# A change to a kernel

A Trainium2 kernel in raw Bass. Each change is traced through the code before it is run; then its result is given, and at the end why.

## The inputs

The reference program's inputs, by name, type and shape:

~~~text
L0_attn_x: float32 [8, 1024, 128]
L0_attn_ln_gamma: float32 [128]
L0_attn_ln_beta: float32 [128]
L0_attn_phazor_re: float32 [128]
L0_attn_phazor_im: float32 [128]
L0_attn_phazor_init_re: float32 [128]
L0_attn_phazor_init_im: float32 [128]
L0_attn_last_conv_re: float32 [128]
L0_attn_last_conv_im: float32 [128]
L0_attn_w1: float32 [128, 512]
L0_attn_b1: float32 [512]
L0_attn_w2: float32 [512, 128]
L0_attn_b2: float32 [128]
L0_ffn_router_w: float32 [8, 128]
L0_ffn_w1: float32 [8, 256, 128]
L0_ffn_b1: float32 [8, 256]
L0_ffn_w2: float32 [8, 128, 256]
L0_ffn_b2: float32 [8, 128]
~~~

## The kernel

This version passes the check below. Parts that the changes do not touch are left out, as marked.

~~~python
import concourse.bass as bass
from concourse import mybir
from contextlib import ExitStack
BATCHES, LENGTH, D = 8, 1024, 128
FF = 512
EXPERTS, EF = 8, 256
TILE = 128
TPB = LENGTH // TILE
TOKENS = BATCHES * LENGTH
HALF = 512
FC = FF // 128
EC = EF // 128
# ... lines 13 to 18 left out
EXP_HALVINGS = 7
# ... lines 20 to 26 left out
NP = len(PAIRS)
ROW = 272
REGION = TOKENS + TILE
ZERO_TILE = NP * REGION // TILE
PACK = 11
GROUP = 4
NOWHERE = 2 * ZERO_TILE
R_RES, R_PA, R_PB, R_ID = D, 2 * D, 2 * D + 1, 2 * D + 2
EARLY_BATCHES = 6
EARLY = (EARLY_BATCHES * LENGTH - NP * (TILE - 1)) // TILE
TILES = (TOKENS + NP * (TILE - 1)) // TILE
# ... lines 38 to 44 stand in the diff
    f32r = mybir.dt.float32r
    bf16 = mybir.dt.bfloat16
    i32 = mybir.dt.int32
    u32 = mybir.dt.uint32
# ... lines 49 to 52 left out
    out_rows = out.rearrange("b t d -> (b t) d")
    ctx = ExitStack()
    with ctx, nc.allow_low_precision(reason="counts of at most 64 are whole in bf16"):
        def sb(name, shape, dt=f32):
            return ctx.enter_context(nc.sbuf_tensor(name, shape, dt))
# ... lines 58 to 74 left out
        work = sb("work", [128, 18, LENGTH])
# ... lines 76 to 135 left out
        gap = sb("gap", [128, TPB, 1])
        th = sb("th", [128, TPB, 1])
# ... lines 138 to 150 stand in the diff
        ones_f = sb("ones_f", [128, 128])
        mean_f = sb("mean_f", [128, 128])
# ... lines 153 to 156 left out
        thr = sb("thr", [NP, BATCHES * TPB])
        slot_i = sb("slot_i", [NP, TILES], i32)
        slot_n = sb("slot_n", [NP, TILES])
# ... lines 160 to 167 stand in the diff
        base_t = sb("base_t", [NP, 1])
        pair_i = sb("pair_i", [NP, 1], i32)
# ... lines 170 to 176 left out
        n_tiles = sb("n_tiles", [NP, 1])
# ... lines 178 to 182 left out
        inside = sb("inside", [NP, TILES])
        facts = sb("facts", [NP, 128])
        valid = sb("valid", [NP, 1])
        valid_b = sb("valid_b", [NP, 128])
        beyond = sb("beyond", [128, TILES])
        mask = sb("mask", [128, TILES], u32)
        table = sb("table", [128, TILES], i32)
        tin = [sb(f"tin{k}", [128, ROW]) for k in range(INS)]
# ... lines 191 to 197 stand in the diff
        def bank(name, k=1):
            return ctx.enter_context(nc.psum_tensor(name, [128, k * HALF], f32))
        turn_p = bank("turn_p", 2)
        up_p = [bank(f"up_p{k}") for k in range(3)]
        route_p = bank("route_p")
        down_p = bank("down_p", 2)
# ... lines 204 to 214 stand in the diff
        s_mw2 = sem("expert_down_weights_loaded")
        s_x = sem("x_loaded")
        s_sort = [sem(f"batch_sorted{b}") for b in range(BATCHES)]
        s_in = [sem(f"tile_loaded{k}") for k in range(INS)]
        s_rw = sem("ring_copied")
        s_put = [sem(f"tile_stored{k}") for k in range(OUTS)]
# ... lines 221 to 251 left out
        s_x1 = sem("x1_ready")
# ... lines 253 to 263 left out
        s_sc2 = sem("x2_scales")
        s_xm = sem("xm_ready")
        s_t4 = sem("xm_turned")
        s_xmt = sem("xm_t_ready")
        s_rt = sem("router_done")
        s_tv = sem("choice_order")
        s_gap = sem("gap_ready")
        s_tanh = sem("tanh_ready")
        s_chosen = sem("pairs_chosen")
        s_place = sem("places_counted")
# ... lines 274 to 277 left out
        s_pad_at = sem("pad_rows_ready")
        s_pad = sem("pads_stored")
        s_tc = sem("tile_counts_done")
        s_tn = sem("tile_numbers_ready")
        s_ts = sem("tile_sums_done")
        s_tf = sem("tile_facts_ready")
        s_tp = sem("tile_products_done")
        s_tv2 = sem("tile_table_order")
        s_table = sem("tile_table_ready")
# ... lines 287 to 294 left out
        s_o = sem("tile_result_ready")
        block = ctx.enter_context(nc.Block())
        LAST = BATCHES - 1
        def after(eng, semaphore, count):
            if count > 0:
                eng.wait_ge(semaphore, count)
# ... lines 301 to 310 left out
        def live(b):
            return 0 <= b <= LAST
        def live_tile(s):
            return 0 <= s < TILES
        def xm_of(b):
            return rows[b % ROWBUFS][:, :, 0:D]
# ... lines 317 to 338 stand in the diff
        def tile_range(stage):
            return (0, EARLY) if stage == 0 else (EARLY, TILES)
        @block.sync
        def _(sp):
            sp.dma_start(par[:, :], cols).then_inc(s_par, 16)
            sp.dma_start(batch_of(resid, 0), x_dram[0, :, :, :]).then_inc(s_x, 16)
            for dst, src in ((w1_sb, w1), (w2_sb[:, :, :], w2.rearrange("(c p) d -> p c d", p=128)),
                             (b2_rows, b2), (router_sb[:, :], router)):
                sp.dma_start(dst, src).then_inc(s_w, 16)
            sp.wait_ge(s_x, 16)
            sp.dma_start(batch_of(resid, 1), x_dram[1, :, :, :]).then_inc(s_x, 16)
            sp.dma_start(mw1_sb, mw1).then_inc(s_mw1, 16)
            sp.dma_start(tiled(mw2_sb[:, :]), mw2.rearrange("e (c p) d -> p (e c) d", p=128)).then_inc(s_mw2, 16)
            for b in range(2, BATCHES):
                sp.wait_ge(s_x, b * 16)
# ... lines 354 to 369 stand in the diff
                    n = min(GROUP, TILES - s)
                    sp.load(tile_sp[s // GROUP % 2][0:n], table[0:1, s:s + n])
                at = sp.snap(tile_sp[s // GROUP % 2][s % GROUP], min_val=0, max_val=ZERO_TILE)
                after(sp, s_o, s - INS + 1)
# ... lines 374 to 390 stand in the diff
        @block.gpsimd
        def _(pool):
            g = nc.gpsimd
            made, ordered = [0], [0]
            def link(ins):
                made[0] += 1
                ins.then_inc(s_pc, 1)
                pool.wait_ge(s_pc, made[0])
# ... lines 399 to 408 left out
            g.affine_select(out=ident[:, :], in_=ident[:, :], compare_op=ALU.not_equal, fill=1.0, base=0,
                            pattern=[[-1, 128]], channel_multiplier=1).then_inc(s_ident, 1)
# ... lines 411 to 418 left out
            def decay():
# ... lines 420 to 422 left out
                for k in range(EXP_DEGREE):
                    last = g.tensor_scalar(yk[:, k:k + 1], y, -1.0 / 2 ** EXP_HALVINGS, 1.0 / (k + 1),
# ... lines 425 to 433 left out
            def sort_constants():
# ... lines 435 to 437 left out
                for q in range(ROWBUFS):
                    g.memset(rows[q][:, :, R_ID + 1:], 0.0)
# ... lines 440 to 446 stand in the diff
                g.iota(row_i[:, :], [[TILE, TILES]], base=0, channel_multiplier=1)
                g.iota(base_i[:, :], [[0, 1]], base=0, channel_multiplier=REGION // TILE)
                link(g.iota(pair_i[:, :], [[0, 1]], base=0, channel_multiplier=1))
                link(g.affine_select(out=strict[:, :], in_=strict[:, :], compare_op=ALU.is_gt, fill=0.0, base=0,
                                     pattern=[[1, 128]], channel_multiplier=-1))
                g.tensor_copy(strict_b[:, :], strict[:, :])
                g.tensor_copy(region_b[:, 0, :], all_i[:, :])
                g.tensor_copy(region_b[:, 1, :], spill_i[:, :])
# ... lines 455 to 461 stand in the diff
            def x0_scales(b):
                pool.wait_ge(s_x0m, b + 1)
                after(pool, s_sc0, b)
# ... lines 465 to 481 left out
            def x2_scales(b):
                pool.wait_ge(s_x2m, b + 1)
                after(pool, s_xm, b)
                g.tensor_tensor(tmp[:, 6, :], mom2[:, :, 0], neg_one[:, :], ALU.mult)
                then(g.tensor_tensor(tmp[:, 7, :], mom2[:, :, 1], eps[:, :], ALU.add))
                then(g.tensor_tensor(scale2[:, :], tmp[:, 7, :], neg_half[:, 0:TPB], ALU.pow))
                g.tensor_tensor(shift2[:, :], tmp[:, 6, :], scale2[:, :], ALU.mult).then_inc(s_sc2, 1)
# ... lines 489 to 493 left out
            def sort_rows(b, tiles):
                if tiles[0] == 0:
                    pool.wait_ge(s_pos, b + 1)
                    pool.wait_ge(s_prob, b + 1)
                    pool.wait_ge(s_xm, b + 1)
                for j in tiles:
                    g.indirect_dma_start(sorted_dram, bass.IndirectOffsetOnAxis(pos[b % 2][:, j:j + 1], 0),
                                         rows[b % ROWBUFS][:, j, :], None).then_inc(s_sort[b], 16)
            def iteration(i):
# ... lines 503 to 514 stand in the diff
                    sort_rows(chosen_b, range(2, TPB))
            decay()
# ... lines 517 to 523 left out
            for i in range(LAST + 1):
                iteration(i)
# ... lines 526 to 543 stand in the diff
            a.wait_ge(s_par, 16)
            def load_table(function, k):
                s_.activation(spare_a[:, k:k + 1], par[:, BETA:BETA + 1], function)
            load_table(ACT.Silu, 0)
            def silu_act(b, c):
                for h in range(2):
                    k = b * 2 * FC + 2 * c + h
                    a.wait_ge(s_up, k + 1)
                    after(a, s_dn, b * FC + (c - 1))
                    s_.activation(half(silu[c % 2], h), up_p[k % 3][:, :], ACT.Silu, bias=b1_all[:, c:c + 1])\
                        .then_inc(s_silu, 1)
# ... lines 555 to 559 left out
            def x1_norm(b):
                a.wait_ge(s_sc1, b + 1)
                after(a, s_t3, b)
                for j in range(TPB):
                    last = s_.activation(h2[:, j, :], x1[b % 2][:, j, :], ACT.Identity, bias=shift1[:, j:j + 1],
                                         scale=scale1[:, j:j + 1])
                last.then_inc(s_h2, 1)
            def high(b):
                a.wait_ge(s_t3, b + 1)
                after(a, s_up, b * 2 * FC)
                s_.activation(h_hi[:, :], turn_p[:, :], ACT.Copy).then_inc(s_hi, 1)
            def x0_norm(b):
                a.wait_ge(s_sc0, b + 1)
                after(a, s_t1, b)
                for j in range(TPB):
                    last = s_.activation(hn[:, j, :], tile_of(resid, b, j), ACT.Identity,
                                         bias=shift0[b % 2][:, 1, j:j + 1], scale=scale0[b % 2][:, 1, j:j + 1])
                last.then_inc(s_hn, 1)
            def x0_plain_norm(b):
                after(a, s_x1, b)
                for j in range(TPB):
# ... lines 581 to 592 stand in the diff
                s_.activation(xm_t, turn_p[:, :], ACT.Copy).then_inc(s_xmt, 1)
            def probabilities(b):
                q = rows[b % ROWBUFS]
                a.wait_ge(s_gap, b + 1)
                s_.activation(th[:, :, :], gap[:, :, :], ACT.Tanh).then_inc(s_tanh, 1)
                a.wait_ge(s_tanh, b + 1)
                s_.activation(q[:, :, R_PA:R_PA + 1], th[:, :, :], ACT.Identity, bias=half_pow[:, 0:1], scale=0.5)
                s_.activation(q[:, :, R_PB:R_PB + 1], th[:, :, :], ACT.Identity, bias=half_pow[:, 0:1], scale=-0.5)\
                    .then_inc(s_prob, 1)
            def iteration(i):
                b0, b1, b2, b3, chosen_b = i - 1, i + 1, i + 2, i + 3, i - 2
# ... lines 604 to 625 left out
            def bias_diagonals():
# ... lines 627 to 631 left out
                for e in range(EXPERTS):
                    last = s_.activation(diag2[:, e * D:(e + 1) * D], ident[:, :], ACT.Copy,
                                         scale=par[:, MB2 + e:MB2 + e + 1])
                last.then_inc(s_diag, 1)
            def folded_copies():
                for k in range(4):
                    a.wait_ge(s_fold, k + 1)
                    s_.activation(half(mw1_c, k), (up_p + [route_p])[k][:, :], ACT.Copy).then_inc(s_folded, 1)
# ... lines 640 to 662 left out
            x1_norm(0)
            high(0)
# ... lines 665 to 673 stand in the diff
                s_.activation(xt[s % 2][:, :], xt_p, ACT.Identity, bias=one_col[:, :]).then_inc(s_xs, 1)
            def gelu(s):
                a.wait_ge(s_mid, s + 1)
                after(a, s_y, s - 1)
                s_.activation(hid_t[s % 2][:, :], mid_p[s % 2][:, :], ACT.Gelu).then_inc(s_gelu, 1)
            def weights(s):
                if s == 0:
                    a.wait_ge(s_table, 1)
                    a.wait_ge(s_folded, 4)
                if s == EARLY:
                    a.wait_ge(s_table, 2)
# ... lines 685 to 687 left out
                at = both_experts(a.snap(packed_a[s // GROUP % 2][s % GROUP]))
                after(a, s_mid, s - RING + 1)
                for k in range(2):
                    last = s_.activation(ring[s % RING][:, k * EF:(k + 1) * EF], mw1_c[:, bass.ds(at[k], EF)], ACT.Copy)
                last.then_inc(s_rw, 1)
            packed_a = [[a.alloc_register(f"packed_a{q}{k}") for k in range(GROUP)] for q in range(2)]
            for s in range(-3, TILES):
                if live_tile(s + 1):
                    gelu(s + 1)
                if live_tile(s + 3):
# ... lines 698 to 706 stand in the diff
                    probabilities(LAST)
        @block.tensor
        def _(pe):
            t = nc.tensor
            def turned(src, done):
                for j in range(TPB):
                    last = t.transpose(turn_p[:, j * TILE:(j + 1) * TILE], src(j), ident[:, :])
                last.then_inc(done, 1)
            def mlp_up(b, c):
                if c == 0:
                    pe.wait_ge(s_lo, b + 1)
                k = slice(c * 128, (c + 1) * 128)
                for h in range(2):
                    n = b * 2 * FC + 2 * c + h
                    after(pe, s_silu, n - 2)
                    dst = up_p[n % 3][:, :]
                    t.matmul(dst, w1_hi[:, k], half(h_lo, h), start=True, stop=False)
                    t.matmul(dst, w1_hi[:, k], half(h_hi, h), start=False, stop=False)
                    t.matmul(dst, w1_lo[:, k], half(h_hi, h), start=False, stop=True).then_inc(s_up, 1)
            def mlp_down(b, c):
                if c == 0:
                    after(pe, s_x2, b)
                    for h in range(2):
                        t.matmul(half(down_p, h), ones[:, :], b2_hi_lo[:, :], start=True, stop=False,
                                 skip_group_check=True)
                    for h in range(2):
                        t.matmul(half(down_p, h), ident[:, :], x1[b % 2][:, h * TPB // 2:(h + 1) * TPB // 2, :],
                                 start=False, stop=False, skip_group_check=True)
                pe.wait_ge(s_silu, b * 2 * FC + 2 * c + 2)
                for j in range(TPB):
                    last = t.matmul(down_p[:, j * D:(j + 1) * D], silu[c % 2][:, j * TILE:(j + 1) * TILE],
                                    w2_sb[:, c, :], start=False, stop=c == FC - 1, skip_group_check=True)
                last.then_inc(s_dn, 1)
# ... lines 740 to 752 left out
            def h2_turn(b):
# ... lines 754 to 756 left out
                after(pe, s_xmt, b - 1)
                turned(lambda j: h2[:, j, :], s_t3)
            def xm_turn(b):
# ... lines 760 to 767 stand in the diff
                after(pe, s_pos, b)
                for j in range(TPB):
                    last = t.matmul(logit_p[:, j, :], xm_t[:, j * TILE:(j + 1) * TILE], router_sb[:, :],
                                    start=True, stop=True)
                last.then_inc(s_rt, 1)
            def place(b):
                pe.wait_ge(s_chosen, b + 1)
# ... lines 775 to 785 left out
                for k in range(2):
                    last = t.matmul(place_p, ones_b[0:1, :], region_b[:, k:k + 1, :].to_broadcast([1, TPB, NP]),
                                    start=False, stop=k == 1, skip_group_check=True)
                last.then_inc(s_place, 1)
# ... lines 790 to 811 stand in the diff
                if early:
                    mlp_up(i, 0)
# ... lines 814 to 821 left out
                if live(i):
                    mlp_down(i, 0)
# ... lines 824 to 839 stand in the diff
                if live(b1):
# ... lines 841 to 850 left out
            for c in range(FC):
                last = t.matmul(down_p[:, c:c + 1], w1_sb[:, c * 128:(c + 1) * 128], par[:, BETA:BETA + 1],
                                start=True, stop=True)
            last.then_inc(s_b1raw, 1)
# ... lines 855 to 862 left out
            for k in range(2):
                pe.wait_ge(s_folded, k + 1)
                t.matmul(up_p[k][:, :], ones_f[:, :], half(diag2, k), start=True, stop=True).then_inc(s_fold, 1)
            conv_turn(0)
            h2_turn(0)
# ... lines 868 to 875 stand in the diff
                if s < 2:
                    pe.wait_ge(s_silu, BATCHES * 2 * FC)
                after(pe, s_gelu, s - 1)
                for c in range(2 * EC):
                    last = t.matmul(mid_p[s % 2][:, c * TILE:(c + 1) * TILE], ring[s % RING][:, c * 128:(c + 1) * 128],
                                    xt[s % 2][:, :], start=True, stop=True)
                last.then_inc(s_mid, 1)
            def tile_turn(s):
                pe.wait_ge(s_in[s % INS], 16 * (s // INS + 1))
                if s == 0:
                    pe.wait_ge(s_x2, BATCHES)
                after(pe, s_xs, s)
# ... lines 888 to 898 stand in the diff
            def experts_of(s):
                if s == 0:
                    pe.wait_ge(s_table, 1)
                if s == EARLY:
                    pe.wait_ge(s_table, 2)
# ... lines 904 to 909 left out
            at = {}
# ... lines 911 to 934 left out
        def _(v):
            d = nc.vector
            made, taken, ordered, chose, tabled = [0], [0], [0], [0], [0]
            def link(ins, meanwhile=None):
                made[0] += 1
                ins.then_inc(s_vc, 1)
                if meanwhile is not None:
                    meanwhile()
                v.wait_ge(s_vc, made[0])
# ... lines 944 to 949 left out
            def chain(ins):
                ins.then_inc(s_tv, 1)
                chose[0] += 1
                v.wait_ge(s_tv, chose[0])
            def chain_t(ins):
                ins.then_inc(s_tv2, 1)
                tabled[0] += 1
                v.wait_ge(s_tv2, tabled[0])
# ... lines 958 to 966 left out
            def aggregates(stats, mom, done):
# ... lines 968 to 970 left out
                last.then_inc(done, 1)
# ... lines 972 to 974 left out
            def x2_sum(b):
                v.wait_ge(s_dn, (b + 1) * FC)
                if live(b - ROWBUFS):
                    v.wait_ge(s_sort[b - ROWBUFS], 16 * TPB)
                d.tensor_tensor(x2_of(b), tiled(down_p[:, :]), batch_of(resid, b), ALU.add).then_inc(s_x2, 1)
            def x2_stats(b):
                v.wait_ge(s_x2, b + 1)
                after(v, s_sc2, b)
                moments(lambda j: x2_of(b)[:, j, :], stats2, mom2, s_x2m)
            def x1_sum(b):
# ... lines 985 to 989 left out
                d.tensor_tensor(x1[b % 2], xn, tiled(turn_p[:, :]), ALU.add).then_inc(s_x1, 1)
                v.wait_ge(s_x1, b + 1)
# ... lines 992 to 1018 left out
            def low(b):
                v.wait_ge(s_hi, b + 1)
                d.tensor_tensor(h_lo[:, :], turn_p[:, :], h_hi[:, :].bitcast(f32), ALU.subtract).then_inc(s_lo, 1)
            def wide(ap, n=EXPERTS):
                return ap.to_broadcast([128, TPB, n])
            def choose(b):
                v.wait_ge(s_rt, b + 1)
                chain(d.tensor_reduce(best[:, :, :], logit_p, AX, ALU.max))
                chain(d.tensor_tensor(scored[:, :, :], logit_p, wide(best[:, :, :]), ALU.is_equal))
                chain(d.tensor_tensor(scored[:, :, :], scored[:, :, :], wide(order[:, :, :]), ALU.mult))
                chain(d.tensor_reduce(pick1[:, :, :], scored[:, :, :], AX, ALU.max))
                chain(d.tensor_tensor(first[:, :, :], scored[:, :, :], wide(pick1[:, :, :]), ALU.is_equal))
                chain(d.scalar_tensor_tensor(out=masked[:, :, :], in0=first[:, :, :], scalar=-LARGE, in1=logit_p,
                                             op0=ALU.mult, op1=ALU.add))
                chain(d.tensor_reduce(runner[:, :, :], masked[:, :, :], AX, ALU.max))
                chain(d.tensor_tensor(scored[:, :, :], masked[:, :, :], wide(runner[:, :, :]), ALU.is_equal))
                chain(d.tensor_tensor(scored[:, :, :], scored[:, :, :], wide(order[:, :, :]), ALU.mult))
                chain(d.tensor_reduce(pick2[:, :, :], scored[:, :, :], AX, ALU.max))
                d.tensor_tensor(best[:, :, :], best[:, :, :], runner[:, :, :], ALU.subtract)
                d.tensor_tensor(first_low[:, :, :], pick1[:, :, :], pick2[:, :, :], ALU.is_gt)
                chain(d.tensor_tensor(code[:, :, :], pick1[:, :, :], pick2[:, :, :], ALU.add))
                after(v, s_tanh, b)
                d.scalar_tensor_tensor(out=gap[:, :, :], in0=first_low[:, :, :], scalar=-0.5, in1=best[:, :, :],
                                       op0=ALU.add, op1=ALU.mult).then_inc(s_gap, 1)
                chain(d.tensor_tensor(chosen[:, :, :], wide(code[:, :, :], NP), wide(pair_code[:, :, :], NP),
                                      ALU.is_equal))
                chain(d.tensor_reduce(in_batch[:, :], chosen[:, :, :].rearrange("p t e -> p e t"), AX, ALU.add))
                if b == 0:
                    d.tensor_copy(before[1][:, :], in_batch[:, :]).then_inc(s_chosen, 1)
# ... lines 1048 to 1055 stand in the diff
                d.tensor_copy(rows[b % ROWBUFS][:, :, R_ID:R_ID + 1].bitcast(u32), batch_of2(token, b))
                if live(b - 2):
                    v.wait_ge(s_sort[b - 2], 16 * TPB)
                d.tensor_reduce(pos[b % 2][:, :].unsqueeze(2), placed[:, :, :], AX, ALU.add).then_inc(s_pos, 1)
            def batch_of2(ap, b):
# ... lines 1061 to 1066 stand in the diff
                chain_t(d.tensor_reduce(ab_sum[:, 1:2], run_cmp[:, :], AX, ALU.add))
                chain_t(d.tensor_tensor(ab_sum[:, 1:2], ab_sum[:, 1:2], pair_t[:, :], ALU.add))
# ... lines 1069 to 1071 left out
                                       op0=ALU.mult, op1=ALU.add)
            def tile_numbers(stage):
# ... lines 1074 to 1080 stand in the diff
                    d.tensor_reduce(n_tiles[:, :], reached[:, :], AX, ALU.add).then_inc(s_tn, 1)
                else:
                    chain_t(d.tensor_reduce(n_tiles[:, :], reached[:, :], AX, ALU.add))
                    d.tensor_tensor(n_tiles[:, :], n_tiles[:, :], used[:, :], ALU.subtract).then_inc(s_tn, 1)
                v.wait_ge(s_tn, stage + 1)
            def tile_windows(stage):
                n = tile_range(stage)[1] - tile_range(stage)[0]
                v.wait_ge(s_ts, stage + 1)
# ... lines 1089 to 1103 left out
            def tile_table(stage):
                low_s, high_s = tile_range(stage)
                n = high_s - low_s
                v.wait_ge(s_tp, stage + 1)
                d.tensor_tensor(fact_n[:, 0:n], fact_p[:, 0:n], first_n[:, 0:n], ALU.add)
                chain_t(d.tensor_tensor(beyond[:, 0:n], valid_p[:, 0:n], row_n[:, 0:n], ALU.is_le))
                d.tensor_scalar(table[0:1, low_s:high_s], fact_n[0:1, 0:n], float(ZERO_TILE), None, ALU.min)
                d.tensor_copy(table[32:33, low_s:high_s], fact_n[32:33, 0:n])
                d.tensor_scalar(mask[:, low_s:high_s], beyond[:, 0:n], float(SKIPPED), None, ALU.mult)\
                    .then_inc(s_table, 1)
                v.wait_ge(s_table, stage + 1)
            def iteration(i):
                b0, b1, b2, b4, chosen_b = i - 1, i + 1, i + 2, i + 4, i - 2
# ... lines 1117 to 1130 left out
                    x_moments(b4, counted)
                if live(chosen_b):
# ... lines 1133 to 1142 stand in the diff
                    convolution(b2)
            def weights():
# ... lines 1145 to 1150 left out
                d.tensor_tensor(b1_all[:, :], down_p[:, 0:FC], par[:, B1:B1 + FC], ALU.add).then_inc(s_b1, 1)
            def tables(early):
# ... lines 1153 to 1155 left out
                for k in range(1, POWERS):
                    d.tensor_tensor(sq[:, 0:2], zz[:, k - 1, :], zz[:, k - 1, :], ALU.mult)
                    last = d.tensor_tensor(sq[:, 2:3], zz[:, k - 1, 0:1], zz[:, k - 1, 1:2], ALU.mult)
# ... lines 1159 to 1200 left out
            def first_moments(k):
# ... lines 1202 to 1204 left out
                if 2 <= k < 2 + TPB // 2:
                    for j in range(2 * (k - 2), 2 * (k - 1)):
                        last = d.bn_stats(stats0[:, j, :], resid[:, j, :])
# ... lines 1208 to 1214 left out
            def flat_constants():
                for e in range(EXPERTS):
                    d.memset(order[:, :, e:e + 1], float(2 ** (EXPERTS - 1 - e)))
                for k, (p, q) in enumerate(PAIRS):
                    d.memset(pair_code[:, :, k:k + 1], float(2 ** (EXPERTS - 1 - p) + 2 ** (EXPERTS - 1 - q)))
# ... lines 1220 to 1226 stand in the diff
            v.wait_ge(s_decay, 1)
            v.wait_ge(s_tab, 1)
# ... lines 1229 to 1238 left out
            low(0)
            convolution(1)
# ... lines 1241 to 1248 stand in the diff
                if s % GROUP == 0:
                    n = min(GROUP, TILES - s)
                    v.load(packed_v[s // GROUP % 2][0:n], table[32:33, s:s + n])
                return both_experts(v.snap(packed_v[s // GROUP % 2][s % GROUP]))
            def part(s, e):
                return tin[s % INS][:, (R_PA, R_PB)[e]:(R_PA, R_PB)[e] + 1]
# ... lines 1255 to 1261 left out
            def second_bias(s):
# ... lines 1263 to 1267 left out
                d.tensor_tensor(out_id[s % OUTS][:, :], tin[s % INS][:, R_ID:R_ID + 1].bitcast(u32), mask[:, s:s + 1],
                                ALU.bitwise_or)
# ... lines 1270 to 1286 stand in the diff
                if live_tile(s + 1):
                    first_bias(s + 1)
                if live_tile(s):
# ... lines 1290 to 1302 stand in the diff
                if s == Tail.sums:
                    tile_windows(1)
# ... lines 1305 to 1334 left out
~~~

## The check

Each version is built for the chip and then run in the instruction-level simulator with its race detector on. The run must end, and the outputs must be finite and agree with the reference within bounds. A version can fail by a data race, a semaphore race, a deadlock, NaN or inf, wrong values, a read of memory that it has not written, or a refusal by the build. The simulator fills memory that was never written with NaN and refuses most reads of bytes that still belong to an earlier tile.

## Change 1, to the kernel above

~~~diff
--- before.py
+++ after.py
@@ -38,7 +38,11 @@
 SKIPPED = 1 << 16
 ROWBUFS = 3
 INS = 8
-OUTS = 4
+YS = 4
+OUTS = 16
+PAD_PARTS, PAD_ROWS = 4, 16
+PAD_SENDS = TILE // (PAD_PARTS * PAD_ROWS)
+PADS = NP * PAD_PARTS
 RING = 4
 def block_moe_kernel(nc, x, cols, w1, w2, b2, router, mw1, mw2, out):
     f32 = mybir.dt.float32
@@ -138,13 +142,13 @@
         chosen = sb("chosen", [128, TPB, NP], bf16)
         in_batch = sb("in_batch", [128, NP], bf16)
         before = [sb(f"before{q}", [128, NP], bf16) for q in range(2)]
+        spread = sb("spread", [128, NP, PAD_PARTS], bf16)
         placed = sb("placed", [128, TPB, NP])
         pos = [sb(f"pos{q}", [128, TPB], u32) for q in range(2)]
         token = sb("token", [128, BATCHES * TPB], u32)
         strict = sb("strict", [128, 128])
         strict_b = sb("strict_b", [128, 128], bf16)
         ones_b = sb("ones_b", [128, 128], bf16)
-        region_i = sb("region_i", [1, NP], i32)
         all_i = sb("all_i", [1, NP], i32)
         spill_i = sb("spill_i", [1, NP], i32)
         region_b = sb("region_b", [1, 2, NP], bf16)
@@ -160,8 +164,12 @@
         first_n = sb("first_n", [128, TILES])
         row_i = sb("row_i", [128, TILES], i32)
         row_n = sb("row_n", [128, TILES])
-        region_f = sb("region_f", [1, NP])
-        pad_at = sb("pad_at", [1, NP], i32)
+        pad_at = sb("pad_at", [PADS, PAD_SENDS], u32)
+        pad_base = sb("pad_base", [PADS, PAD_SENDS])
+        pad_i = sb("pad_i", [PADS, 1], u32)
+        pad_part = sb("pad_part", [PADS, 1], u32)
+        pad_bits = sb("pad_bits", [PADS, 1], u32)
+        pad_n = sb("pad_n", [PADS, 2])
         zeros = sb("zeros", [128, ROW])
         fact_n = sb("fact_n", [128, TILES])
         base_i = sb("base_i", [NP, 1], i32)
@@ -191,7 +199,8 @@
         xt = [sb(f"xt{q}", [128, 128]) for q in range(2)]
         hid_t = [sb(f"hid_t{q}", [128, 2 * EF]) for q in range(2)]
         biased = [sb(f"biased{q}", [128, D]) for q in range(2)]
-        result = [sb(f"result{k}", [128, D]) for k in range(OUTS)]
+        result = [work[:, k * D // LENGTH, k * D % LENGTH:k * D % LENGTH + D] for k in range(OUTS)]
+        pad_zeros = work[0:PADS, 4:9, :].rearrange("p a b -> p (a b)")[:, 0:PAD_ROWS * ROW]
         out_id = [sb(f"out_id{k}", [128, 1], u32) for k in range(OUTS)]
         sorted_dram = nc.dram_tensor("sorted_rows", (NP * REGION + TILE, ROW), f32, kind="Internal").ap()
         sorted_tiles = sorted_dram.rearrange("(n p) r -> n p r", p=TILE)
@@ -204,11 +213,13 @@
         logit_p = route_p[:, 0:TPB * EXPERTS].rearrange("p (t e) -> p t e", e=EXPERTS)
         place_p = route_p[:, TPB * EXPERTS:TPB * (EXPERTS + NP)].rearrange("p (t e) -> p t e", e=NP)
         mid_p = up_p[0:2]
-        y_p, xt_p = [down_p[:, 0:2 * D], up_p[2][:, 0:2 * D]], down_p[:, HALF:HALF + TILE]
-        count_p, sum_p = turn_p[0:NP, HALF:HALF + 1], turn_p[0:NP, HALF + 1:HALF + 2]
-        pad_p = turn_p[0:1, HALF + 64:HALF + 64 + NP]
-        fact_p = turn_p[:, HALF + 128:HALF + 128 + TILES]
-        valid_p = turn_p[:, HALF + 256:HALF + 256 + TILES]
+        y_p = [part[:, k * 2 * D:(k + 1) * 2 * D] for k in range(2) for part in (down_p, up_p[2])]
+        xt_p = down_p[:, HALF:HALF + TILE]
+        facts_at = TPB * (EXPERTS + NP)
+        count_p, sum_p = route_p[0:NP, facts_at:facts_at + 1], route_p[0:NP, facts_at + 1:facts_at + 2]
+        pad_p = route_p[0:PADS, facts_at + 2:facts_at + 3]
+        fact_p = route_p[:, facts_at + 4:facts_at + 4 + TILES - EARLY]
+        valid_p = route_p[:, facts_at + 4 + TILES - EARLY:facts_at + 4 + 2 * (TILES - EARLY)]
         s_par = sem("params_loaded")
         s_w = sem("weights_loaded")
         s_mw1 = sem("expert_up_weights_loaded")
@@ -317,22 +328,18 @@
         def x2_of(b):
             return rows[b % ROWBUFS][:, :, R_RES:R_RES + D]
         class Tail:
-            norm = 0
-            choose_sixth = 0
-            place_sixth = 1
-            tanh_sixth = 1
-            positions_sixth = 2
-            turn = 1
-            evict = 2
-            logits = 3
-            choose = 3
-            tanh = 4
-            place = 5
-            positions = 5
-            counts = 5
-            sums = 6
-            facts = 7
-            pads = 12
+            place_sixth = -1
+            norm = 1
+            turn = 3
+            evict = 3
+            logits = 4
+            choose = 4
+            tanh = 6
+            place = 7
+            counts = 7
+            sums = 8
+            facts = 9
+            stored = 2
         def both_experts(packed):
             at = (EXPERTS - 1) * EF
             return packed & at, (packed >> PACK) & at
@@ -354,16 +361,11 @@
                 sp.dma_start(batch_of(resid, b), x_dram[b, :, :, :]).then_inc(s_x, 16)
             sp.wait_ge(s_zeros, 1)
             sp.dma_start(sorted_tiles[ZERO_TILE, :, :], zeros[:, :]).then_inc(s_zero, 16)
-            def pads(pairs):
-                sp.load(pad_sp[0:len(pairs)], pad_at[0:1, pairs[0]:pairs[-1] + 1])
-                for k in pairs:
-                    at = sp.snap(pad_sp[k - pairs[0]], min_val=0, max_val=NP * REGION - TILE)
-                    sp.dma_start(sorted_dram[bass.ds(at, TILE), :], zeros[:, :]).then_inc(s_pad, 16)
             def tile(s):
                 if s == EARLY:
                     sp.wait_ge(s_table, 2)
                     sp.wait_ge(s_zero, 16)
-                    sp.wait_ge(s_pad, 16 * NP)
+                    sp.wait_ge(s_pad, 16 * PAD_SENDS)
                     for b in range(EARLY_BATCHES, BATCHES):
                         sp.wait_ge(s_sort[b], 16 * TPB)
                 if s % GROUP == 0:
@@ -374,17 +376,11 @@
                 sp.dma_start(tin[s % INS][:, :], sorted_tiles[bass.ds(at, 1), :, :].rearrange("a p r -> (a p) r"))\
                     .then_inc(s_in[s % INS], 16)
             tile_sp = [[sp.alloc_register(f"tile_sp{q}{k}") for k in range(GROUP)] for q in range(2)]
-            pad_sp = [sp.alloc_register(f"pad_sp{k}") for k in range(GROUP)]
             sp.wait_ge(s_table, 1)
             for s in range(TILES):
                 if s == 0:
                     for b in range(EARLY_BATCHES):
                         sp.wait_ge(s_sort[b], 16 * TPB)
-                if Tail.pads <= s < Tail.pads + NP // GROUP:
-                    if s == Tail.pads:
-                        sp.wait_ge(s_pad_at, 1)
-                    k = (s - Tail.pads) * GROUP
-                    pads(range(k, k + GROUP))
                 tile(s)
             for k in range(OUTS):
                 sp.wait_ge(s_put[k], 16 * len(range(k, TILES, OUTS)))
@@ -440,7 +436,7 @@
                 g.iota(token[:, :], [[TILE, BATCHES * TPB]], base=0, channel_multiplier=1)
                 g.iota(spill_i[:, :], [[TILE, NP]], base=0, channel_multiplier=0)
                 g.iota(all_i[:, :], [[TOKENS, NP]], base=0, channel_multiplier=0)
-                g.iota(region_i[:, :], [[REGION, NP]], base=0, channel_multiplier=0)
+                g.iota(pad_i[:, :], [[0, 1]], base=0, channel_multiplier=1)
                 g.memset(zeros[:, :], 0.0).then_inc(s_zeros, 1)
                 g.iota(thr_i[:, :], [[TILE, BATCHES * TPB]], base=TILE, channel_multiplier=0)
                 g.iota(slot_i[:, :], [[1, TILES]], base=0, channel_multiplier=0)
@@ -455,7 +451,6 @@
                 g.tensor_copy(thr[:, :], thr_i[:, :])
                 g.tensor_copy(slot_n[:, :], slot_i[:, :])
                 g.tensor_scalar(first_n[0:1, :], slot_i[0:1, :], 1.0, float(NOWHERE), ALU.mult, ALU.add)
-                g.tensor_copy(region_f[:, :], region_i[:, :])
                 g.tensor_copy(row_n[:, :], row_i[:, :])
                 g.tensor_copy(base_t[:, :], base_i[:, :])
                 g.tensor_copy(pair_t[:, :], pair_i[:, :]).then_inc(s_const, 1)
@@ -503,12 +498,17 @@
                 b0, b1, b2, b3, chosen_b = i - 1, i + 1, i + 2, i + 3, i - 2
                 if live(b1):
                     x1_scales(b1)
-                if live(b0):
+                if live(b0) and i < LAST:
                     x2_scales(b0)
+                if i == LAST:
+                    pool.wait_ge(s_x1, BATCHES)
+                    g.memset(pad_zeros, 0.0)
                 if live(b3):
                     x0_scales(b3)
                 if live(chosen_b):
                     sort_rows(chosen_b, range(0, 2))
+                if i == LAST:
+                    x2_scales(b0)
                 if live(b2):
                     v_product(b2)
                 if live(chosen_b):
@@ -526,18 +526,18 @@
             def store(s):
                 pool.wait_ge(s_o, s + 1)
                 k = s % OUTS
-                g.indirect_dma_start(out_rows, bass.IndirectOffsetOnAxis(out_id[k][:, :], 0), result[k][:, :], None,
+                g.indirect_dma_start(out_rows, bass.IndirectOffsetOnAxis(out_id[k][:, :], 0), result[k], None,
                                      bounds_check=TOKENS - 1, oob_is_err=False).then_inc(s_put[k], 16)
             x2_scales(LAST)
-            for s in range(TILES + 1):
-                if live_tile(s - 1):
-                    store(s - 1)
-                if Tail.positions_sixth <= s < Tail.positions_sixth + 4:
-                    k = 2 * (s - Tail.positions_sixth)
-                    sort_rows(LAST - 1, range(k, k + 2))
-                if Tail.positions < s <= Tail.positions + TPB:
-                    k = s - Tail.positions - 1
-                    sort_rows(LAST, range(k, k + 1))
+            sort_rows(LAST - 1, range(TPB))
+            for s in range(TILES):
+                if s == Tail.stored:
+                    sort_rows(LAST, range(TPB))
+                    pool.wait_ge(s_pad_at, 1)
+                    for k in range(PAD_SENDS):
+                        g.indirect_dma_start(sorted_dram, bass.IndirectOffsetOnAxis(pad_at[:, k:k + 1], 0), pad_zeros,
+                                             None).then_inc(s_pad, 16)
+                store(s)
         @block.scalar
         def _(a):
             s_ = nc.scalar
@@ -581,12 +581,13 @@
                     last = s_.activation(xn[:, j, :], tile_of(resid, b, j), ACT.Identity,
                                          bias=shift0[b % 2][:, 0, j:j + 1], scale=scale0[b % 2][:, 0, j:j + 1])
                 last.then_inc(s_xn, 1)
-            def x2_norm(b):
+            def x2_norm(b, tiles=range(TPB)):
                 a.wait_ge(s_sc2, b + 1)
-                for j in range(TPB):
+                for j in tiles:
                     last = s_.activation(xm_of(b)[:, j, :], x2_of(b)[:, j, :], ACT.Identity, bias=shift2[:, j:j + 1],
                                          scale=scale2[:, j:j + 1])
-                last.then_inc(s_xm, 1)
+                if tiles[-1] == TPB - 1:
+                    last.then_inc(s_xm, 1)
             def xm_copy(b):
                 a.wait_ge(s_t4, b + 1)
                 after(a, s_rt, b)
@@ -665,9 +666,17 @@
             x0_plain_norm(1)
             x0_norm(2)
             a.wait_ge(s_b1, 1)
-            for i in range(0, LAST + 1):
+            for i in range(0, LAST):
                 iteration(i)
+            silu_act(LAST, 0)
+            silu_act(LAST, 1)
+            probabilities(LAST - 2)
+            silu_act(LAST, 2)
+            x2_norm(LAST - 1)
+            silu_act(LAST, 3)
+            xm_copy(LAST - 1)
             load_table(ACT.Gelu, 1)
+            probabilities(LAST - 1)
             def x_copy(s):
                 a.wait_ge(s_xt, s + 1)
                 after(a, s_mid, s - 1)
@@ -698,9 +707,9 @@
                     x_copy(s + 3)
                     weights(s + 3)
                 if s == Tail.norm:
-                    x2_norm(LAST)
-                if s == Tail.tanh_sixth:
-                    probabilities(LAST - 1)
+                    x2_norm(LAST, range(0, TPB // 2))
+                if s == Tail.norm + 1:
+                    x2_norm(LAST, range(TPB // 2, TPB))
                 if s == Tail.evict:
                     xm_copy(LAST)
                 if s == Tail.tanh:
@@ -760,8 +769,6 @@
                 pe.wait_ge(s_xm, b + 1)
                 if live(b + 3):
                     pe.wait_ge(s_u, b + 4)
-                if b == LAST:
-                    pe.wait_ge(s_table, 1)
                 turned(lambda j: xm_of(b)[:, j, :], s_t4)
             def route(b):
                 pe.wait_ge(s_xmt, b + 1)
@@ -790,22 +797,21 @@
             def tile_counts(stage):
                 b = EARLY_BATCHES if stage == 0 else BATCHES
                 pe.wait_ge(s_chosen, b)
-                if stage == 0:
-                    pe.wait_ge(s_xmt, b - 1)
-                else:
-                    pe.wait_ge(s_xmt, BATCHES)
                 if stage == 1:
-                    t.matmul(pad_p, ones_b[:, 0:1], before[b % 2][:, :], start=True, stop=True)
-                t.matmul(count_p, before[b % 2][:, :], ones_b[:, 0:1], start=True, stop=True)\
+                    t.matmul(pad_p, spread[:, :, :].rearrange("p e q -> p (e q)"), ones_b[:, 0:1],
+                             start=True, stop=True, skip_group_check=True)
+                t.matmul(count_p, before[b % 2][:, :], ones_b[:, 0:1], start=True, stop=True, skip_group_check=True)\
                     .then_inc(s_tc, 1)
             def tile_sums(stage):
                 pe.wait_ge(s_tn, stage + 1)
-                t.matmul(sum_p, strict[0:NP, 0:NP], n_tiles[:, :], start=True, stop=True).then_inc(s_ts, 1)
+                t.matmul(sum_p, strict[0:NP, 0:NP], n_tiles[:, :], start=True, stop=True, skip_group_check=True)\
+                    .then_inc(s_ts, 1)
             def tile_facts(stage):
                 pe.wait_ge(s_tf, stage + 1)
                 n = tile_range(stage)[1] - tile_range(stage)[0]
-                t.matmul(fact_p[:, 0:n], facts[:, :], inside[:, 0:n], start=True, stop=True)
-                t.matmul(valid_p[:, 0:n], valid_b[:, :], inside[:, 0:n], start=True, stop=True).then_inc(s_tp, 1)
+                t.matmul(fact_p[:, 0:n], facts[:, :], inside[:, 0:n], start=True, stop=True, skip_group_check=True)
+                t.matmul(valid_p[:, 0:n], valid_b[:, :], inside[:, 0:n], start=True, stop=True, skip_group_check=True)\
+                    .then_inc(s_tp, 1)
             def iteration(i):
                 b0, b1, b2, chosen_b = i - 1, i + 1, i + 2, i - 2
                 early = i == 0
@@ -824,16 +830,9 @@
                     mlp_up(i, 2)
                 if live(chosen_b):
                     place(chosen_b)
-                    if chosen_b == EARLY_BATCHES - 1:
-                        tile_counts(0)
                 if live(i):
                     mlp_down(i, 1)
-                    if chosen_b == EARLY_BATCHES - 1:
-                        tile_sums(0)
                 if live(b0):
-                    if chosen_b == EARLY_BATCHES - 1:
-                        tile_facts(0)
-                        pe.wait_ge(s_table, 1)
                     xm_turn(b0)
                 if live(i):
                     mlp_up(i, 3)
@@ -868,8 +867,22 @@
             pe.wait_ge(s_wsplit, 1)
             pe.wait_ge(s_b1, 1)
             pe.wait_ge(s_folded, 6)
-            for i in range(0, LAST + 1):
+            for i in range(0, LAST):
                 iteration(i)
+            mlp_up(LAST, 0)
+            mlp_up(LAST, 1)
+            place(LAST - 2)
+            tile_counts(0)
+            mlp_down(LAST, 0)
+            mlp_up(LAST, 2)
+            mlp_down(LAST, 1)
+            tile_sums(0)
+            mlp_up(LAST, 3)
+            tile_facts(0)
+            xm_turn(LAST - 1)
+            mlp_down(LAST, 2)
+            route(LAST - 1)
+            mlp_down(LAST, 3)
             def tile_up(s):
                 pe.wait_ge(s_xs, s + 1)
                 pe.wait_ge(s_rw, s + 1)
@@ -888,11 +901,11 @@
                 t.transpose(xt_p, tin[s % INS][:, 0:D], ident[:, :]).then_inc(s_xt, 1)
             def tile_down(s, a_at, b_at):
                 pe.wait_ge(s_gelu, s + 1)
-                after(pe, s_o, s - 1)
+                after(pe, s_o, s - YS + 1)
                 for c in range(2 * EC):
                     e = c // EC
                     at = (a_at, b_at)[e] + (c % EC) * D
-                    last = t.matmul(y_p[s % 2][:, e * D:(e + 1) * D], hid_t[s % 2][:, c * 128:(c + 1) * 128],
+                    last = t.matmul(y_p[s % YS][:, e * D:(e + 1) * D], hid_t[s % 2][:, c * 128:(c + 1) * 128],
                                     mw2_sb[:, bass.ds(at, D)], start=c % EC == 0, stop=c % EC == EC - 1,
                                     skip_group_check=True)
                 last.then_inc(s_y, 1)
@@ -1048,8 +1061,12 @@
                 else:
                     if b == LAST:
                         v.wait_ge(s_tc, 1)
-                    d.tensor_tensor(before[(b + 1) % 2][:, :], before[b % 2][:, :], in_batch[:, :], ALU.add)\
-                        .then_inc(s_chosen, 1)
+                    last = d.tensor_tensor(before[(b + 1) % 2][:, :], before[b % 2][:, :], in_batch[:, :], ALU.add)
+                    if b == LAST:
+                        chain(last)
+                        last = d.tensor_copy(spread[:, :, :],
+                                             before[(b + 1) % 2][:, :].unsqueeze(2).to_broadcast([128, NP, PAD_PARTS]))
+                    last.then_inc(s_chosen, 1)
             def positions(b):
                 v.wait_ge(s_place, b + 1)
                 chain(d.tensor_tensor(placed[:, :, :], place_p, chosen[:, :, :], ALU.mult))
@@ -1061,6 +1078,14 @@
                 return ap[:, b * TPB:(b + 1) * TPB].unsqueeze(2)
             def pair_facts():
                 v.wait_ge(s_const, 1)
+                chain_t(d.tensor_tensor(pad_part[:, :], pad_i[:, :], pad_bits[:, :], ALU.bitwise_and))
+                d.tensor_copy(pad_n[:, 0:1], pad_i[:, :])
+                chain_t(d.tensor_copy(pad_n[:, 1:2], pad_part[:, :]))
+                chain_t(d.tensor_scalar(pad_n[:, 1:2], pad_n[:, 1:2], float(PAD_ROWS - REGION // PAD_PARTS), None, ALU.mult))
+                chain_t(d.tensor_scalar(pad_n[:, 0:1], pad_n[:, 0:1], float(REGION // PAD_PARTS), pad_n[:, 1:2],
+                                        ALU.mult, ALU.add))
+                for k in range(PAD_SENDS):
+                    d.tensor_scalar(pad_base[:, k:k + 1], pad_n[:, 0:1], float(k * PAD_PARTS * PAD_ROWS), None, ALU.add)
                 chain_t(d.tensor_scalar(run_cmp[:, :], run_start[:, :], pair_t[:, :], None, ALU.is_le))
                 d.tensor_reduce(ab_sum[:, 0:1], run_cmp[:, :], AX, ALU.add)
                 chain_t(d.tensor_tensor(run_cmp[:, :], run_cmp[:, :], run_weight[:, :], ALU.mult))
@@ -1074,7 +1099,7 @@
                 v.wait_ge(s_tc, stage + 1)
                 chain_t(d.tensor_copy(cnt[:, :], count_p))
                 if stage == 1:
-                    d.tensor_tensor(pad_at[:, :], pad_p, region_f[:, :], ALU.add).then_inc(s_pad_at, 1)
+                    d.tensor_scalar(pad_at[:, :], pad_base[:, :], pad_p, None, ALU.add).then_inc(s_pad_at, 1)
                 chain_t(d.tensor_scalar(reached[:, :], thr[:, :], 0.0 if stage == 0 else 1.0 - TILE, cnt[:, :],
                                         ALU.add, ALU.is_le))
                 if stage == 0:
@@ -1133,10 +1158,6 @@
                     positions(chosen_b)
                 if live(b2):
                     scans(b2, rotated)
-                if chosen_b == EARLY_BATCHES - 1:
-                    tile_numbers(0)
-                    tile_windows(0)
-                    tile_table(0)
                 if live(b1):
                     low(b1)
                 if live(b2):
@@ -1220,7 +1241,8 @@
                 for k in range(1, EXPERTS - 1):
                     d.memset(run_start[:, k - 1:k], float(PAIRS.index((k, k + 1))))
                     d.memset(run_weight[:, k - 1:k], float(k + 1 - EXPERTS))
-                link(d.memset(facts[:, :], 0.0))
+                d.memset(facts[:, :], 0.0)
+                link(d.memset(pad_bits[:, :], PAD_PARTS - 1))
             flat_constants()
             v.wait_ge(s_par, 16)
             tables(first_moments)
@@ -1241,8 +1263,16 @@
             x_moments(3, x_statistics(3))
             iteration(0)
             pair_facts()
-            for i in range(1, LAST + 1):
+            for i in range(1, LAST):
                 iteration(i)
+            choose(LAST - 2)
+            x2_sum(LAST - 1)
+            positions(LAST - 2)
+            x2_stats(LAST - 1)
+            tile_numbers(0)
+            tile_windows(0)
+            tile_table(0)
+            choose(LAST - 1)
             def experts_of(s):
                 if s == EARLY:
                     v.wait_ge(s_table, 2)
@@ -1270,17 +1300,18 @@
             def first_expert(s):
                 v.wait_ge(s_y, s + 1)
                 v.wait_ge(s_b9, s + 1)
-                d.scalar_tensor_tensor(out=biased[s % 2][:, :], in0=y_p[s % 2][:, 0:D], scalar=part(s, 0),
+                d.scalar_tensor_tensor(out=biased[s % 2][:, :], in0=y_p[s % YS][:, 0:D], scalar=part(s, 0),
                                        in1=biased[s % 2][:, :], op0=ALU.mult, op1=ALU.add).then_inc(s_o1, 1)
             def second_expert(s):
                 v.wait_ge(s_o1, s + 1)
-                d.scalar_tensor_tensor(out=result[s % OUTS][:, :], in0=y_p[s % 2][:, D:2 * D], scalar=part(s, 1),
+                d.scalar_tensor_tensor(out=result[s % OUTS], in0=y_p[s % YS][:, D:2 * D], scalar=part(s, 1),
                                        in1=biased[s % 2][:, :], op0=ALU.mult, op1=ALU.add).then_inc(s_o, 1)
             at = {}
             packed_v = [[v.alloc_register(f"packed_v{q}{k}") for k in range(GROUP)] for q in range(2)]
             v.wait_ge(s_folded, 6)
             x2_sum(LAST)
             x2_stats(LAST)
+            positions(LAST - 1)
             for s in range(-1, TILES):
                 if live_tile(s):
                     first_expert(s)
@@ -1290,13 +1321,9 @@
                     second_expert(s)
                 if live_tile(s + 1):
                     second_bias(s + 1)
-                if s == Tail.choose_sixth:
-                    choose(LAST - 1)
-                if s == Tail.positions_sixth:
-                    positions(LAST - 1)
                 if s == Tail.choose:
                     choose(LAST)
-                if s == Tail.positions:
+                if s == Tail.place:
                     positions(LAST)
                 if s == Tail.counts:
                     tile_numbers(1)
~~~

### Trace

1. The diff in order.
 - Constants: `YS = 4`, `OUTS = 16`, and the PAD constants.
 - SBUF: new `spread` and `pad_*` tensors. `result` becomes 16 views of `work` planes 0-1, and `pad_zeros` is `work` planes 4-8.
 - PSUM: `y_p` gets four slots in two banks. `count_p`, `sum_p`, `pad_p`, `fact_p` and `valid_p` move from `turn_p` to `route_p`.
 - Tail: new schedule numbers.
 - SP: its pad stores go, and `s_pad` counts 16 * PAD_SENDS.
 - Pool: `pad_i` iota, `pad_zeros` memset, reordered `x2_scales`, and scatter pads at s == 2.
 - ACT: last iteration unrolled, `x2_norm` split.
 - PE: s_xmt and s_table waits dropped, last iteration unrolled, `s_o` wait loosened to s - 3.
 - DVE: `spread` copy, pad facts, last iteration unrolled, `positions(LAST - 1)` before the tail.

2. Pad numbers. Old loops give NP = 28, so PADS = 112, PAD_SENDS = 128 / 64 = 2 and REGION / 4 = 2080. For partition p = 4e + q, `pad_n` becomes 2080p + q(16 - 2080) = 8320e + 16q. `pad_base` adds 64k and `pad_p` adds the pair's count. Sixteen rows for each q and k cover 128 rows from the count. The last end is at most 27 * 8320 + 8192 + 128 = 28 * 8320, within `sorted_dram`. The source row is 16 * 272 = 4352 of 5120 elements. The numbers hold.

3. Who writes the pad operands? `pad_bits` is set by a linked DVE memset. `pad_i` is set by the Pool before `s_const`, on which `pair_facts` waits. The arithmetic is chained. `spread` is copied after `chain(last)` and carries `s_chosen` 8, on which `tile_counts(1)` waits. `pad_at` has `s_pad_at`. The PSUM pointer scalar `pad_p` is a [112, 1] operand on DVE, which can read PSUM. Nothing here is unwritten.

4. Is `pad_zeros` free and written before use? The memset waits for `s_x1` 8, so batch 7's convolution has been consumed. Later `then` links in `x2_scales(6)` wait for Pool instructions behind the memset before the scatter. `result` is first written in the tail, after `x2_sum(7)`. Whether another view shares planes 0-1 lies in left-out lines.

5. Does the unrolled last iteration lock up? PE: up 0, up 1, `place(5)`, counts, down 0, up 2, down 1, sums, up 3, facts, `xm_turn(6)`. ACT `silu_act(7, 2)` needs s_dn 29 (down 0), and `silu_act(7, 3)` needs 30 (down 1); both precede on PE. `probabilities(5)` needs `s_gap` 6 from `choose(5)`, whose `s_rt` 6 comes from iteration 6. DVE `tile_numbers(0)` needs `s_tc` 1 and `tile_windows(0)` needs `s_ts` 1, both from PE without a return wait. The Pool's `sort_rows(5, ...)` needs `s_pos` 6, `s_prob` 6 and `s_xm` 6, none depending on `x2_scales(6)`. No cycle appears.

6. Does the tail lock up? The Pool holds store(2) until `s_pos` 8 and `s_pad_at` 1, both produced at DVE s = 7. DVE has 16 result slots, so s = 7 reuses none. `positions(6)` needs `place(6)`, which needs `s_chosen` 7 from the earlier `choose(6)`. Batch 7: norm at s = 1 and 2, turn and evict at 3, logits and choose at 4, tanh at 6, place at 7. Each producer comes no later than its reader. Tile 20's wait for `s_table` 2 follows facts at 9. The printed waits can all be met.

7. Do the moved PSUM columns fit? TILES = 11748 // 128 = 91 and EARLY = 2588 // 128 = 20. facts_at = 8 * 36 = 288, and 292 + 2 * 71 = 434 of 512. Columns are disjoint. A start on one group clears bits for the whole bank in the quadrants it writes, but PE finishes each group before the next start, so sums survive.

8. Do two engines meet in one bank? The Trainium skill's PSUM page says a TensorE write and a VectorE read of one bank and quadrant collide even at disjoint columns. In the tile loop, `y_p[0]` is `down_p[:, 0:256]` and `y_p[2]` is `down_p[:, 256:512]`: one bank, same 128 partitions. `tile_down(2)` has `after(pe, s_o, s - YS + 1)`, a count of -1, so no wait. It needs `s_gelu` 3; `gelu(2)` needs `s_mid` 3 and `s_y` 1; `tile_up(2)` needs `s_xs` and `s_rw`. None derives from `s_o` 1. DVE's `first_expert(0)` reads `y_p[0]` after `s_y` 1. Middle trip: `tile_down(40)` waits for `s_o` 37, that is tiles 0-36, while tile 38's read is in the same bank and unordered. Last trip: `tile_down(90)` waits for 87 while tile 88 may be being read. The older text waited for s - 1, which covers tile s - 2. The s_o order is lost and the printed lines put nothing in its place.

9. The same question on `route_p`. `place(5)` increments `s_place`, then `tile_counts(0)` writes `count_p` with only `s_chosen` 6, already met. DVE `positions(5)` reads `place_p` in that bank after `s_place` 6. Nothing orders the read against the count write. Next, `route(6)` waits for `s_xmt` 7 and `s_pos` 6, while `tile_table(0)` reads `fact_p` and `valid_p` in the bank; the removed `pe.wait_ge(s_table, 1)` before `xm_turn` used to stand ahead of it. Now `s_xmt` 7 descends from `x2_stats(6)`, issued before the table work.

10. Is bank order something this kernel relies on? `route` keeps `after(pe, s_pos, b)`, although `logit_p` and `place_p` share no columns and `place(b)` is ordered already through `choose(b)`. The former `y_p` pair also used two banks though one had room. Those lines fit bank-level ordering, which the new layout breaks in several places.

11. Weighing. Pad arithmetic, writers and waits close. The foremost fault is PE's write of `y_p[(s + 2) % 4]` beside DVE's read of `y_p[s % 4]` in one bank, recurring over the tail, with the `route_p` pairs earlier in time. A detector going by order should report a PSUM bank conflict first; one going only by byte ranges could let this through, since columns are disjoint. The wide scatter's acceptance by the builder is a smaller doubt. The forecast is a data race of the bank kind.

Verdict before the run: it fails with a data race (chance of passing: 38 in 100).

### Result

The version failed with a data race.

~~~text
PsumBankConflict: PSUM bank conflict (core 0): DVE READ(route_p) and the earlier PE WRITE(route_p) both use PSUM bank 5, partitions 0-31, and nothing orders them: the earlier instruction is PE instruction #800 and engine DVE is only synchronized with PE instructions through #799.
Prior Instruction I-5700 :  PE Matmult wait:S[pairs_chosen]>=6 out=[dt.float32@route_p_set+288:[[512, 28], [1, 1]]] in=[dt.bfloat16@ones_b_set:[[128, 128], [1, 1]], dt.bfloat16@before0_set:[[28, 128], [1, 28]]] start_tensor_calc=True stop_tensor_calc=True tile_size=(128, 32) tile_position=(0, 0)  update:S[tile_counts_done]++1
Current Instruction I-10967 : DVE TensorTensor wait:S[places_counted]>=6 out=[dt.float32@placed_set:[[224, 128], [1, 224]]] in=[dt.float32@route_p_set+64:[[512, 128], [1, 224]], dt.bfloat16@chosen_set:[[224, 128], [1, 224]]] op=AluOpType.mult  update:S[choice_order]++1
~~~

## Trying a fix

Step 9 found this fault: PE #800 is `tile_counts(0)` writing `route_p+288` after `pairs_chosen` 6, beside DVE's read of `route_p+64` in `positions(5)`. Steps 8 and 9 name its siblings in `route(6)` and `tile_down`. PE needs `s_pos`, `s_table` and `s_o` waits; `place = 6` lets stage 1 wait for `positions(7)`.

~~~diff
--- before.py
+++ after.py
@@ -336,5 +336,5 @@
             choose = 4
             tanh = 6
-            place = 7
+            place = 6
             counts = 7
             sums = 8
@@ -774,4 +774,6 @@
                 pe.wait_ge(s_xmt, b + 1)
                 after(pe, s_pos, b)
+                if b == LAST - 1:
+                    pe.wait_ge(s_table, 1)
                 for j in range(TPB):
                     last = t.matmul(logit_p[:, j, :], xm_t[:, j * TILE:(j + 1) * TILE], router_sb[:, :],
@@ -798,4 +800,5 @@
                 b = EARLY_BATCHES if stage == 0 else BATCHES
                 pe.wait_ge(s_chosen, b)
+                pe.wait_ge(s_pos, b)
                 if stage == 1:
                     t.matmul(pad_p, spread[:, :, :].rearrange("p e q -> p (e q)"), ones_b[:, 0:1],
@@ -902,5 +905,5 @@
             def tile_down(s, a_at, b_at):
                 pe.wait_ge(s_gelu, s + 1)
-                after(pe, s_o, s - YS + 1)
+                after(pe, s_o, s - 1)
                 for c in range(2 * EC):
                     e = c // EC
~~~

The count writes now follow `positions(5)` and `positions(7)`, `route(6)` follows the early table's reads, and each `tile_down(s)` follows the reads of tile s - 2 in its bank. The new waits descend from PE work issued earlier, provided the left-out tail loop keeps PE step s + 1 behind DVE step s, as `tile_sums(1)` already needs. Hidden overlaps on `work` and the wide pad scatter remain the larger risk, so passing is somewhat more likely than not. Chance of passing: 66 in 100.

The patched version passed the check.

The run confirms the four edits together; none was tested alone, and the patched version was not run on a chip. The patch cures the fault: each added wait puts a PE write behind DVE's reads of its bank. It gives up PE running ahead of `positions(5)` and `positions(7)` with the counts and ahead of the early table's reads with `route(6)`, and the loosened `s_o` wait, so the four `y_p` slots allow no write ahead that two would not. That the `s_pos` 8 wait is safe rested on a left-out PE loop, as the forecast says.

## Why change 1 failed

The deciding rule is in the message (a bank conflict with no order) and on the Trainium skill's PSUM page: a TensorE write and a VectorE read in one bank and quadrant collide even at disjoint columns. Before the change the count, sum and fact columns lay in `turn_p`, in another bank than `place_p`. `pe.wait_ge(s_table, 1)` before `xm_turn` kept that turn behind the early table's reads. By that page a chip would raise `PSUM_COLLISION` and could return wrong reads when the two overlap in time; not run.

The trace in hindsight. The forecast was right. Step 9 decided it: it names the count write after `place(5)` against the read by `positions(5)`.

Step 11 puts the `y_p` pair foremost but rightly sets the `route_p` pairs earlier in time, and the report is one of those. Step 5 says "both from PE without a return wait", yet `tile_sums` has `pe.wait_ge(s_tn, stage + 1)`, which DVE meets first, so no cycle arises.

The message settles step 11's doubt over byte ranges: disjoint columns are reported. The `y_p` fault of step 8 and step 9's table reads were not reached; the patched version orders both, with `after(pe, s_o, s - 1)` and an `s_table` wait in `route`. Its pass also settles step 11's smaller doubt: the builder accepts the wide scatter. Step 4 left other views of planes 0-1 to unprinted lines.

To carry over. When a PSUM result moves into a bank that another engine uses, or a wait over such a bank is loosened, look for an order, by one wait or a chain of them, between each access by one engine and every access by another in that bank and quadrant, reads and writes alike, even where columns are disjoint.
